# A change to a kernel

A Trainium2 kernel in raw Bass. Each change is traced through the code before it is run; then its result is given, and at the end why.

## The inputs

The reference program's inputs, by name, type and shape:

~~~text
x: float32 [16, 128, 256]
ctx_2048: float32 [16, 128, 256]
itok_BxS_0_1023: int32 [16, 128]
mask_BxS2_bk0: bool [16, 128]
L0_ffn_ln1_w: float32 [256]
L0_ffn_ln2_w: float32 [256]
L0_ffn_wq: float32 [256, 2048]
L0_ffn_wk: float32 [256, 2048]
L0_ffn_wv: float32 [256, 2048]
L0_ffn_wo: float32 [2048, 256]
L0_ffn_gate_w: float32 [16, 256]
L0_ffn_eg_w: float32 [16, 176, 256]
L0_ffn_eu_w: float32 [16, 176, 256]
L0_ffn_ed_w: float32 [16, 256, 176]
L0_ffn_sg_w: float32 [352, 256]
L0_ffn_su_w: float32 [352, 256]
L0_ffn_sd_w: float32 [256, 352]
L1_xattn_W_kvc: float32 [256, 64]
L1_xattn_W_dq: float32 [256, 96]
L1_xattn_W_uq: float32 [96, 2048]
L1_xattn_W_qr: float32 [96, 1024]
L1_xattn_W_uk: float32 [64, 2048]
L1_xattn_W_kr: float32 [64, 64]
L1_xattn_W_uv: float32 [64, 2048]
L1_xattn_W_o: float32 [2048, 256]
L1_ffn_gate_w: float32 [1024, 256]
L1_ffn_up_w: float32 [1024, 256]
L1_ffn_down_w: float32 [256, 1024]
~~~

## The kernel

This version passes the check below. Parts that the changes do not touch are left out, as marked.

~~~python
from contextlib import ExitStack
import concourse.bass as bass
from concourse import mybir
F32 = mybir.dt.float32
F32R = mybir.dt.float32r
I32 = mybir.dt.int32
U8 = mybir.dt.uint8
ALU = mybir.AluOpType
ACT = mybir.ActivationFunctionType
X_AXIS = mybir.AxisListType.X
ds = bass.ds
P = 128
BATCHES = 16
D = 256
KT = D // P
GROUP = 4
GROUPS = BATCHES // GROUP
GW = GROUP * P
# ... lines 19 to 25 left out
def constants_and_state(nc, ctx, ins):
    e = Env()
    def sb(name, shape, dt=F32):
        return ctx.enter_context(nc.sbuf_tensor(name, shape, dt))
    e.X = sb("X", [P, BATCHES, D])
# ... lines 31 to 46 left out
def phase_a(nc, e, ins, w, mw, fw):
    HALF_TILES = BATCHES // 2
    with ExitStack() as ctx:
        def sb(name, shape, dt=F32):
            return ctx.enter_context(nc.sbuf_tensor(f"a_{name}", shape, dt))
        def sem(name):
            return ctx.enter_context(nc.semaphore(f"a_{name}"))
        ctxn = sb("ctxn", [P, BATCHES, D])
# ... lines 55 to 62 left out
        xn = sb("xn", [P, 2, GROUP, D])
# ... lines 64 to 66 left out
        bank = [ctx.enter_context(nc.psum_tensor(f"a_bank{i}", [P, GW], F32)) for i in range(8)]
        xT_ps, sc_ps, pT_ps, av_ps = bank[0:2], bank[2:4], bank[6:8], bank[4:6]
        hT_ps = (bank[0:2], bank[2:4])
# ... lines 70 to 78 left out
        with nc.Block() as block:
# ... lines 80 to 108 left out
            def act_lnT(act, g):
# ... lines 110 to 112 left out
                for k in range(KT):
                    act.activation(lnT[:, g % 2, k], xT_ps[k][:], ACT.Copy, scale=float(D) ** -0.5).then_inc(lnT_out, 1)
# ... lines 115 to 156 left out
            def pe_turn_x(pe, g):
# ... lines 158 to 160 left out
                for k in range(KT):
                    for b in range(GROUP):
                        mm = pe.transpose(xT_ps[k][:, b * P:(b + 1) * P], xn[:, g % 2, b, k * P:(k + 1) * P], e.ident[:])
# ... lines 164 to 186 left out
            def pe_av(pe, g):
# ... lines 188 to 192 left out
                for b in range(GROUP):
                    mm = pe.matmul(av_ps[b // 2][:, (b % 2) * D:(b % 2 + 1) * D], probT[:, g % 2, b * P:(b + 1) * P],
# ... lines 195 to 214 left out
            def _(ve):
# ... lines 216 to 220 left out
                def statistics(half, last):
                    tiles = range(half * HALF_TILES, (half + 1) * HALF_TILES)
                    cols = slice(half * HALF_TILES, (half + 1) * HALF_TILES)
                    for t in tiles:
                        if last is not None and t % GROUP == 0:
# ... lines 226 to 237 left out
                def finish(g):
# ... lines 239 to 243 left out
                    for b in range(GROUP):
                        t = g * GROUP + b
                        done = ve.scalar_tensor_tensor(out=e.X[:, t], in0=av_ps[b // 2][:, (b % 2) * D:(b % 2 + 1) * D],
# ... lines 247 to 290 left out
def phase_attention(nc, e, ins, w, mw, fw):
# ... lines 292 to 295 left out
    with ExitStack() as ctx:
        def sb(name, shape, dt=F32):
            return ctx.enter_context(nc.sbuf_tensor(name, shape, dt))
        def sem(name):
            return ctx.enter_context(nc.semaphore(name))
# ... lines 301 to 309 left out
        ring = [ctx.enter_context(nc.psum_tensor(f"b_ring{i}", [P, GW], F32)) for i in range(RING)]
        sc_ps = [ctx.enter_context(nc.psum_tensor(f"b_sc{i}", [P, GW], F32)) for i in range(2)]
        wo_ps = [ctx.enter_context(nc.psum_tensor(f"b_wo{i}", [P, GW], F32)) for i in range(2)]
# ... lines 313 to 376 left out
        def pe_wo(pe, it, j):
# ... lines 378 to 384 left out
            for b in range(GROUP):
                for h in range(2):
                    mm = parts(pe, wo_ps[b // 2][:, (b % 2) * D:(b % 2 + 1) * D], ao_hi[:, h, b * P:(b + 1) * P],
# ... lines 388 to 460 left out
        def dve_pass(ve, it, first=False, last=False):
            for j in range(STEPS):
# ... lines 463 to 480 left out
                if chunk is not None:
# ... lines 482 to 486 left out
                if chunk is not None:
# ... lines 488 to 582 left out
class Norm:
    def __init__(self, nc, ctx, tag, stats, banks):
        def sb(name, shape, dt=F32):
            return ctx.enter_context(nc.sbuf_tensor(f"{tag}_{name}", shape, dt))
# ... lines 587 to 589 left out
        self.xn = sb("xn", [P, 2, GROUP, D])
        self.banks = banks
        self.depth = len(banks) // KT
        self.chain, self.stats_done, self.ready, self.turned, self.hi_done, self.lo_done = (
            ctx.enter_context(nc.semaphore(f"{tag}_{n}")) for n in ("chain", "stats_done", "ready", "turned", "hi", "lo"))
    def bank(self, g, k):
# ... lines 596 to 607 left out
    for half in range(2):
# ... lines 609 to 627 left out
def norm_low(ve, n, g, hi, lo, weight=None):
    for k in range(KT):
        ve.wait_ge(n.hi_done, KT * g + k + 1)
        if weight is None:
            ve.tensor_tensor(lo[:, k], n.bank(g, k)[:], hi[:, k].bitcast(F32), ALU.subtract).then_inc(n.lo_done, 1)
        else:
            ve.scalar_tensor_tensor(out=lo[:, k], in0=n.bank(g, k)[:], scalar=weight[:, k:k + 1], in1=hi[:, k].bitcast(F32),
                                    op0=ALU.mult, op1=ALU.subtract).then_inc(n.lo_done, 1)
def norm_tensor(pe, n, ident, g):
# ... lines 637 to 639 left out
    for k in range(KT):
        for b in range(GROUP):
            mm = pe.transpose(n.bank(g, k)[:, b * P:(b + 1) * P], n.xn[:, g % 2, b, k * P:(k + 1) * P], ident)
# ... lines 643 to 655 left out
def norm_high(act, n, g, hi, weight=None):
    act.wait_ge(n.turned, g + 1)
    for k in range(KT):
        scale = 1.0 if weight is None else weight[:, k:k + 1]
        act.activation(hi[:, k], n.bank(g, k)[:], ACT.Copy, scale=scale).then_inc(n.hi_done, 1)
# ... lines 661 to 673 left out
UP, DOWN, WCOLS = KT * P, 2 * KT * P, 2 * KT * P + D
class MoeWeights:
    def __init__(self, nc, ctx):
        def sb(name, shape, dt=F32):
            return ctx.enter_context(nc.sbuf_tensor(f"m_{name}", shape, dt))
        self.hi = sb("hi", [P, SLOTS, WCOLS], F32R)
        self.lo = sb("lo", [P, SLOTS, WCOLS], F32R)
def phase_moe(nc, e, ins, mw):
# ... lines 682 to 686 left out
    with ExitStack() as ctx:
        def sb(name, shape, dt=F32):
            return ctx.enter_context(nc.sbuf_tensor(name, shape, dt))
        def sem(name):
            return ctx.enter_context(nc.semaphore(name))
# ... lines 692 to 707 left out
        bank = [ctx.enter_context(nc.psum_tensor(f"m_bank{i}", [P, GW], F32)) for i in range(8)]
        g_ps, u_ps, o_ps = bank[0:2], bank[2:4], bank[6:8]
        cwT_ps = (bank[4], bank[5], bank[7], bank[6])
        nrm = Norm(nc, ctx, "m", e.stats, bank[0:4])
# ... lines 712 to 722 left out
        g_done, u_done, silu_done, gated_done, inner_done = (
            sem(n) for n in ("g_done", "u_done", "silu_done", "gated_done", "inner_done"))
# ... lines 725 to 762 left out
        def pe_logits(pe, g):
# ... lines 764 to 766 left out
            for t in range(g * GROUP, (g + 1) * GROUP):
                out = o_ps[0][:, t * 2 * EXPERTS:(t + 1) * 2 * EXPERTS]
                for k in range(KT):
                    for h in (hT_hi, hT_lo):
                        mm = pe.matmul(out, h[:, k, t * P:(t + 1) * P], gate_parts[:, k].rearrange("p a e -> p (a e)"),
                                       start=(t == 0 and k == 0 and h is hT_hi), stop=(k == KT - 1 and h is hT_lo),
# ... lines 773 to 775 left out
        def pe_gate_up(pe, it, i):
# ... lines 777 to 781 left out
            for base, out, done, free in ((0, g_ps[par], g_done, gated_done), (UP, u_ps[par], u_done, inner_done)):
# ... lines 783 to 789 left out
        def pe_down(pe, it, i):
# ... lines 791 to 796 left out
            for b in range(GROUP):
                c = slice(b * P, (b + 1) * P)
                mm = parts(pe, o_ps[b // 2][:, (b % 2) * D:(b % 2 + 1) * D], in_hi[:, i % RING, c], in_lo[:, i % RING, c],
# ... lines 800 to 803 left out
        def pe_pass(pe, it, first=False):
            for i in range(STEPS):
                if not (first and i < 2):
                    pe_gate_up(pe, it, i)
                if (before := lagging(it, i, first)) is not None:
                    pe_down(pe, *before)
        def act_silu(act, it, i):
            S = it * STEPS + i
            act.wait_ge(g_done, S + 1)
            act.activation(g_ps[i % 2][:], g_ps[i % 2][:], ACT.Silu).then_inc(silu_done, 1)
        def act_hi(act, it, i):
            S = it * STEPS + i
            act.wait_ge(inner_done, S + 1)
# ... lines 817 to 834 left out
        def ve_pass(ve, it, first=False, last=False):
            for i in range(STEPS):
# ... lines 837 to 839 left out
                ve.wait_ge(silu_done, S + 1)
                ve.tensor_tensor(gated[:, par], g_ps[par][:], spread_cw[:, j], ALU.mult).then_inc(gated_done, 1)
# ... lines 842 to 845 left out
                ve.tensor_tensor(inner[:, par], u_ps[par][:], gated[:, par], ALU.mult).then_inc(inner_done, 1)
                before = lagging(it, i, first)
                if before is not None and before[1] % SLOTS == SLOTS - 1:
# ... lines 849 to 981 left out
class LatentState:
    def __init__(self, nc, ctx):
        def sb(name, shape, dt=F32):
            return ctx.enter_context(nc.sbuf_tensor(f"l_{name}", shape, dt))
# ... lines 986 to 992 left out
        self.wv_hi = sb("wv_hi", [P, PAIRS, D], F32R)
        self.wv_lo = sb("wv_lo", [P, PAIRS, D], F32R)
        self.tab = sb("tab", [P, 6, P])
def phase_latent_prepare(nc, e, ins, z, qc_hi, qc_lo):
    with ExitStack() as ctx:
        def sb(name, shape, dt=F32):
            return ctx.enter_context(nc.sbuf_tensor(f"k_{name}", shape, dt))
        def sem(name):
            return ctx.enter_context(nc.semaphore(f"k_{name}"))
# ... lines 1002 to 1007 left out
        wo = sb("wo", [P, HEADS, D])
# ... lines 1009 to 1017 left out
        bank = [ctx.enter_context(nc.psum_tensor(f"k_bank{i}", [P, GW], F32)) for i in range(8)]
        qc_ps, absorbed_ps, kvT_ps, kv_ps, kr_ps, wv_ps = bank[2:4], bank[4:6], bank[4], bank[5], bank[6:8], bank[4:8]
        nrm = Norm(nc, ctx, "k", e.stats, bank[0:2])
# ... lines 1021 to 1074 left out
        def pe_outputs(pe):
# ... lines 1076 to 1079 left out
            for p in range(PAIRS):
                for odd in range(2):
                    mm = pe.matmul(wv_ps[p // 2][odd * KVC:(odd + 1) * KVC, (p % 2) * D:(p % 2 + 1) * D],
# ... lines 1083 to 1211 left out
def phase_latent_attention(nc, e, z, qc_hi, qc_lo, fn):
    AHEAD = 2
    with ExitStack() as ctx:
        def sb(name, shape, dt=F32):
            return ctx.enter_context(nc.sbuf_tensor(f"t_{name}", shape, dt))
        def sem(name):
            return ctx.enter_context(nc.semaphore(f"t_{name}"))
# ... lines 1219 to 1226 left out
        bank = [ctx.enter_context(nc.psum_tensor(f"t_bank{i}", [P, GW], F32)) for i in range(8)]
        b_ps, a_ps, pT_ps, sc_ps, wo_ps = bank[0], bank[1:3], bank[3], bank[4:6], bank[6:8]
# ... lines 1229 to 1274 left out
        def pe_turn(pe, it, i, h):
            S = it * PAIRS + i
            pe.wait_ge((norm_even, norm_odd)[h], S + 1)
            if h == 1:
                pe.wait_ge(pT_out, 2 * S + 1)
            elif not known_before(it, i, 1):
                pe.wait_ge(pT_out, 2 * S)
            for b in range(GROUP):
                mm = pe.transpose(pT_ps[:, b * P:(b + 1) * P], prob[:, i % 2, h, b], e.ident[:])
            mm.then_inc(pT_done, 1)
# ... lines 1285 to 1300 left out
        def pe_out(pe, it, i):
# ... lines 1302 to 1305 left out
            for b in range(GROUP):
                c = slice(b * P, (b + 1) * P)
                mm = parts(pe, wo_ps[b // 2][:, (b % 2) * D:(b % 2 + 1) * D], c_hi[:, i % 2, c], c_lo[:, i % 2, c],
                           z.wv_hi[:, i], z.wv_lo[:, i], start=(i == 0 and b % 2 == 0), stop=(i == PAIRS - 1))
            mm.then_inc(wo_done, 1)
        def pe_pass(pe, it, first=False, last=False):
            for i in range(PAIRS):
# ... lines 1313 to 1315 left out
                if before:
                    pe_turn(pe, *before, 0)
# ... lines 1318 to 1320 left out
                if before:
                    pe_turn(pe, *before, 1)
                if ahead:
                    pe_query(pe, *ahead, 1)
                if before:
                    pe_values(pe, *before, ahead=ahead is not None)
# ... lines 1327 to 1439 left out
        with nc.Block() as block:
# ... lines 1441 to 1472 left out
            def _(pe):
# ... lines 1474 to 1481 left out
                for h in range(2):
                    pe_turn(pe, GROUPS - 1, PAIRS - 1, h)
# ... lines 1484 to 1486 left out
FFN = 1024
# ... lines 1488 to 1494 left out
class Quantizer:
    def __init__(self, nc, ctx, tag, width, room=None):
        def sb(name, shape, dt=F32):
            return ctx.enter_context(nc.sbuf_tensor(f"{tag}_{name}", shape, dt))
# ... lines 1499 to 1501 left out
        if room is None:
            room = sb("room", [P, 2 * width])
        self.quot, self.magic = room[:, 0:width], room[:, width:2 * width]
        self.scaled, self.quotients, self.rounded, self.whole, self.restored, self.chain = (
            ctx.enter_context(nc.semaphore(f"{tag}_{s}"))
# ... lines 1507 to 1537 left out
class RawFfnWeights:
    CHUNKS = 6
    WIDTH = 1024
    def __init__(self, nc, ctx):
        self.raw = ctx.enter_context(nc.sbuf_tensor("fw_raw", [P, self.CHUNKS, self.WIDTH], F32))
        self.w_in = ctx.enter_context(nc.semaphore("fw_in"))
class FfnWeights:
    def __init__(self, nc, ctx):
        def sb(name, shape):
            return ctx.enter_context(nc.sbuf_tensor(f"f_{name}", shape, F32R))
        self.gu_hi, self.gu_lo = sb("gu_hi", [P, 2, KT, FFN]), sb("gu_lo", [P, 2, KT, FFN])
        self.down_hi, self.down_lo = sb("down_hi", [P, FFN // P, D]), sb("down_lo", [P, FFN // P, D])
class FfnNorm:
    def __init__(self, nc, ctx):
        def sb(name, shape):
            return ctx.enter_context(nc.sbuf_tensor(f"fn_{name}", shape, F32))
        self.mv = sb("mv", [P, BATCHES, 2])
        self.va, self.rs, self.nt, self.nu, self.shift = (sb(n, [P, BATCHES]) for n in ("va", "rs", "nt", "nu", "shift"))
        self.chain, self.ready = (ctx.enter_context(nc.semaphore(f"fn_{n}")) for n in ("chain", "ready"))
        self.links = 0
    def link(self, ve, instruction):
        self.links += 1
        instruction.then_inc(self.chain, 1)
        ve.wait_ge(self.chain, self.links)
    def aggregate(self, ve, stats, tiles):
        for t in tiles:
            last = ve.bn_aggr(self.mv[:, t], stats[:, t])
        self.link(ve, last)
    def invert(self, ve, c):
        va, rs, nt, nu, shift = (a[:, c] for a in (self.va, self.rs, self.nt, self.nu, self.shift))
        self.link(ve, ve.tensor_scalar(va, self.mv[:, c, 1], LN_EPS, None, ALU.add))
        rsqrt_steps(ve, lambda instruction: self.link(ve, instruction), va, rs, nt, nu)
        ve.scalar_tensor_tensor(out=shift, in0=self.mv[:, c, 0], scalar=-1.0, in1=rs, op0=ALU.mult,
                                op1=ALU.mult).then_inc(self.ready, 1)
class TileQuantizer:
    def __init__(self, nc, ctx, tag, width, over):
        def sb(name, shape, dt=F32):
            return ctx.enter_context(nc.sbuf_tensor(f"{tag}_{name}", shape, dt))
        n = width // BLOCK
        self.n = n
        self.top, self.scale, self.inverse = sb("top", [P, n]), sb("scale", [P, n]), sb("inverse", [P, n])
        self.quot, self.power = sb("quot", [P, width]), sb("power", [P, width])
        self.over = over if over is not None else sb("over", [P, width])[:]
        self.scaled, self.quotients, self.powers, self.magics, self.rounded, self.wholes, self.restored, self.chain = (
            ctx.enter_context(nc.semaphore(f"{tag}_{s}"))
            for s in ("scaled", "quotients", "powers", "magics", "rounded", "wholes", "restored", "chain"))
    def blocks(self, a):
        return a.rearrange("p (n w) -> p n w", w=BLOCK)
    def spread(self, a):
        return a.unsqueeze(2).broadcast_to([P, self.n, BLOCK])
    def ve_scales(self, ve, t, src):
        ve.tensor_reduce(self.top[:], self.blocks(src), X_AXIS, ALU.max, apply_absolute_value=True).then_inc(self.chain, 1)
        ve.wait_ge(self.chain, 2 * t + 1)
        if not (isinstance(t, int) and t == 0):
            ve.wait_ge(self.restored, t)
        ve.tensor_scalar(self.scale[:], self.top[:], 1.0 / FP8_MAX, FP8_EPS, ALU.mult, ALU.max).then_inc(self.chain, 1)
        ve.wait_ge(self.chain, 2 * t + 2)
        ve.reciprocal(self.inverse[:], self.scale[:]).then_inc(self.scaled, 1)
    def pool_quotient(self, pool, t, src):
        pool.wait_ge(self.scaled, t + 1)
        pool.tensor_tensor(self.blocks(self.quot[:]), self.blocks(src), self.spread(self.inverse[:]),
                           ALU.mult).then_inc(self.quotients, 1)
    def ve_power(self, ve, t):
        ve.wait_ge(self.quotients, t + 1)
        ve.tensor_single_scalar(self.power[:].bitcast(I32), self.quot[:].bitcast(I32), EXPONENT,
                                ALU.bitwise_and).then_inc(self.powers, 1)
    def act_magic(self, act, t, least):
        act.wait_ge(self.powers, t + 1)
        if not (isinstance(t, int) and t == 0):
            act.wait_ge(self.wholes, t)
        act.activation(self.over, self.power[:], ACT.Relu, scale=TO_EIGHTHS, bias=least[:, 0:1]).then_inc(self.magics, 1)
    def ve_round(self, ve, t):
        ve.wait_ge(self.magics, t + 1)
        ve.scalar_tensor_tensor(out=self.quot[:], in0=self.over, scalar=MAGIC_LEAST, in1=self.quot[:], op0=ALU.add,
                                op1=ALU.add).then_inc(self.rounded, 1)
    def ve_whole(self, ve, t):
        ve.wait_ge(self.rounded, t + 1)
        ve.scalar_tensor_tensor(out=self.quot[:], in0=self.quot[:], scalar=MAGIC_LEAST, in1=self.over, op0=ALU.subtract,
                                op1=ALU.subtract).then_inc(self.wholes, 1)
    def pool_restore(self, pool, t, out):
        pool.wait_ge(self.wholes, t + 1)
        pool.tensor_tensor(self.blocks(out), self.blocks(self.quot[:]), self.spread(self.scale[:]),
                           ALU.mult).then_inc(self.restored, 1)
def phase_ffn(nc, e, raw, w, fn, out):
    PASSES = BATCHES // 2
    with ExitStack() as ctx:
        def sb(name, shape, dt=F32):
            return ctx.enter_context(nc.sbuf_tensor(f"o_{name}", shape, dt))
        def sem(name):
            return ctx.enter_context(nc.semaphore(f"o_{name}"))
        least = sb("least", [P, 1])
        xn = sb("xn", [P, 2, D])
        xT_hi, xT_lo = sb("xT_hi", [P, 2, KT, P], F32R), sb("xT_lo", [P, 2, KT, P], F32R)
        act_out = sb("act_out", [P, FFN])
# ... lines 1632 to 1643 stand in the diff
        up_done, silu_done, inner_done = sem("up_done"), sem("silu_done"), sem("inner_done")
        i_turned, i_hid, i_lod, down_done, o_out, added, stored = (
            sem(n) for n in ("i_turned", "i_hid", "i_lod", "down_done", "o_out", "added", "stored"))
        def tile_of(x, t):
            return x[:, ds(t, 1)].rearrange("p a d -> p (a d)")
# ... lines 1649 to 1655 stand in the diff
                return t[0][:, c // 2, m, half:half + GW].rearrange("p (a b) -> p a b", a=GROUP)
            return t[1][:, 4 * m:4 * m + 4, (c - 4) * P:(c - 3) * P]
        his, los = (w.gu_hi, w.down_hi), (w.gu_lo, w.down_lo)
        def by_tile(a):
            return a.rearrange("p (a b) -> p a b", a=GROUP)
        def pe_weight(pe, c):
            if c >= 3:
                pe.wait_ge(w_lod, 2 * (c - 2))
            for m, ps in enumerate(weight_banks[c % 3]):
                for a in range(GROUP):
                    at = (a * KT + m) * P if c < 4 else (4 * m + a) * P
                    mm = pe.transpose(ps[:, a * P:(a + 1) * P], raw[:, c, at:at + P], e.ident[:])
            mm.then_inc(w_turned, 1)
        def act_weight(act, c):
            act.wait_ge(w_turned, c + 1)
            for m, ps in enumerate(weight_banks[c % 3]):
                act.activation(chunk_of(his, c, m), by_tile(ps), ACT.Copy).then_inc(w_hid, 1)
        def ve_weight(ve, c):
            for m, ps in enumerate(weight_banks[c % 3]):
                ve.wait_ge(w_hid, 2 * c + m + 1)
                ve.tensor_tensor(chunk_of(los, c, m), by_tile(ps), chunk_of(his, c, m).bitcast(F32), ALU.subtract).then_inc(w_lod, 1)
        def act_norm(act, t, par):
            if not known_below(t, 2):
                act.wait_ge(x_turned, t - 1)
            act.activation(xn[:, par], tile_of(e.X, t), ACT.Identity, scale=fn.rs[:, ds(t, 1)], bias=fn.shift[:, ds(t, 1)])\
                .then_inc(normed, 1)
        def ve_scales_x(ve, t, par):
            ve.wait_ge(normed, t + 1)
            qx.ve_scales(ve, t, xn[:, par])
        def pool_quotient_x(pool, t, par):
            qx.pool_quotient(pool, t, xn[:, par])
        def pool_restore_x(pool, t, par):
            qx.pool_restore(pool, t, xn[:, par])
        def pe_input(pe, t, par):
# ... lines 1690 to 1697 stand in the diff
        def act_input(act, t, par):
            act.wait_ge(x_turned, t + 1)
            if not known_below(t, 2):
                act.wait_ge(up_done, 2 * t - 2)
            act.activation(xT_hi[:, par].rearrange("p k c -> p (k c)"), xT_ps, ACT.Copy).then_inc(x_hid, 1)
        def ve_input(ve, t, par):
            ve.wait_ge(x_hid, t + 1)
            ve.tensor_tensor(xT_lo[:, par].rearrange("p k c -> p (k c)"), xT_ps,
                             xT_hi[:, par].rearrange("p k c -> p (k c)").bitcast(F32), ALU.subtract).then_inc(x_lod, 1)
        def pe_up(pe, t, par):
            pe.wait_ge(x_lod, t + 1)
            for half in range(2):
                cols = slice(half * GW, (half + 1) * GW)
# ... lines 1711 to 1725 stand in the diff
                act.wait_ge(up_done, 2 * t + half + 1)
                if not known_below(t, 1):
                    act.wait_ge(inner_done, 2 * t - 1 + half)
                act.activation(act_out[:, half * GW:(half + 1) * GW], g_ps[half][:], ACT.Silu).then_inc(silu_done, 1)
        def ve_inner(ve, t, par):
            if not known_below(t, 2):
                ve.wait_ge(i_turned, t - 1)
            for half in range(2):
                cols = slice(half * GW, (half + 1) * GW)
                ve.wait_ge(silu_done, 2 * t + half + 1)
                ve.tensor_tensor(inner[:, par, cols], u_ps[half][:], act_out[:, cols], ALU.mult).then_inc(inner_done, 1)
        def ve_scales_i(ve, t, par):
            ve.wait_ge(inner_done, 2 * t + 2)
            qi.ve_scales(ve, t, inner[:, par])
        def pool_quotient_i(pool, t, par):
# ... lines 1741 to 1752 stand in the diff
                    mm = pe.transpose(iT_ps[half][:, a * P:(a + 1) * P], inner[:, par, i * P:(i + 1) * P], e.ident[:])
            mm.then_inc(i_turned, 1)
        def act_turn(act, t):
            act.wait_ge(i_turned, t + 1)
            if not known_below(t, 1):
                act.wait_ge(down_done, t)
            for half in range(2):
                act.activation(iT_hi[:, 4 * half:4 * half + 4].rearrange("p a c -> p (a c)"), iT_ps[half][:], ACT.Copy).then_inc(i_hid, 1)
        def ve_turn(ve, t):
            for half in range(2):
                ve.wait_ge(i_hid, 2 * t + half + 1)
                ve.tensor_tensor(iT_lo[:, 4 * half:4 * half + 4].rearrange("p a c -> p (a c)"), iT_ps[half][:],
                                 iT_hi[:, 4 * half:4 * half + 4].rearrange("p a c -> p (a c)").bitcast(F32),
                                 ALU.subtract).then_inc(i_lod, 1)
        def pe_down(pe, t):
            if not known_below(t, 1):
                pe.wait_ge(o_out, t)
            else:
                pe.wait_ge(w_lod, 2 * CHUNKS)
            for i in range(FFN // P):
                if i % GROUP == 0:
                    pe.wait_ge(i_lod, 2 * t + i // GROUP + 1)
                mm = parts(pe, o_ps, iT_hi[:, i], iT_lo[:, i], w.down_hi[:, i], w.down_lo[:, i],
                           start=(i == 0), stop=(i == FFN // P - 1))
            mm.then_inc(down_done, 1)
        def act_result(act, t, par):
            act.wait_ge(down_done, t + 1)
            if not known_below(t, 2):
                act.wait_ge(added, t - 1)
            act.activation(o_sb[:, par], o_ps, ACT.Copy).then_inc(o_out, 1)
        def pool_add(pool, t, par):
            pool.wait_ge(o_out, t + 1)
            x = tile_of(e.X, t)
            pool.tensor_tensor(x, x, o_sb[:, par], ALU.add).then_inc(added, 1)
        def each(it):
            for par in range(2):
                t = 2 * it + par
                def tile(n, t=t):
                    return None if isinstance(t, int) and not 0 <= t + n < BATCHES else t + n
                yield par, tile
        def pe_pass(pe, it):
            for par, tile in each(it):
                pe_up(pe, tile(0), par)
                if tile(1) is not None:
                    pe_input(pe, tile(1), 1 - par)
# ... lines 1798 to 1804 stand in the diff
                if tile(1) is not None:
                    act_input(act, tile(1), 1 - par)
                if tile(2) is not None:
                    qx.act_magic(act, tile(2), least)
                if tile(3) is not None:
                    act_norm(act, tile(3), 1 - par)
                if tile(-1) is not None:
                    act_turn(act, tile(-1))
                qi.act_magic(act, tile(0), least)
                if tile(-2) is not None:
                    act_result(act, tile(-2), par)
        def ve_pass(ve, it):
            for par, tile in each(it):
                ve_inner(ve, tile(0), par)
                if tile(1) is not None:
                    ve_input(ve, tile(1), 1 - par)
                ve_scales_i(ve, tile(0), par)
                if tile(2) is not None:
                    qx.ve_power(ve, tile(2))
                if tile(-1) is not None:
                    ve_turn(ve, tile(-1))
                qi.ve_power(ve, tile(0))
                if tile(2) is not None:
                    qx.ve_round(ve, tile(2))
                    qx.ve_whole(ve, tile(2))
                if tile(3) is not None:
                    ve_scales_x(ve, tile(3), 1 - par)
                qi.ve_round(ve, tile(0))
                qi.ve_whole(ve, tile(0))
        def pool_pass(pool, it):
            for par, tile in each(it):
                qi_tile = tile(0)
                pool_quotient_i(pool, qi_tile, par)
                if tile(2) is not None:
                    pool_restore_x(pool, tile(2), par)
                if tile(3) is not None:
                    pool_quotient_x(pool, tile(3), 1 - par)
                if tile(-2) is not None:
                    pool_add(pool, tile(-2), par)
                pool_restore_i(pool, qi_tile, par)
        def passes(engine, one_pass):
            one_pass(engine, 0)
            one_pass(engine, 1)
            with engine.Fori(2, PASSES - 2) as it:
                one_pass(engine, it)
            one_pass(engine, PASSES - 2)
            one_pass(engine, PASSES - 1)
        with nc.Block() as block:
            @block.vector
            def _(ve):
                ve.memset(least[:], -MAGIC_LEAST).then_inc(least_set, 1)
                ve_scales_x(ve, 0, 0)
                ve_weight(ve, 0)
                qx.ve_power(ve, 0)
                ve_weight(ve, 1)
                qx.ve_round(ve, 0)
                qx.ve_whole(ve, 0)
                ve_scales_x(ve, 1, 1)
                ve_weight(ve, 2)
                ve_input(ve, 0, 0)
                qx.ve_power(ve, 1)
                ve_weight(ve, 3)
                qx.ve_round(ve, 1)
                qx.ve_whole(ve, 1)
                ve_weight(ve, 4)
                ve_scales_x(ve, 2, 0)
                ve_weight(ve, 5)
                for t in range(EARLY, BATCHES):
                    last = ve.bn_stats(e.stats[:, t], e.X[:, t])
                fn.link(ve, last)
                fn.aggregate(ve, e.stats, range(EARLY, BATCHES))
                fn.invert(ve, slice(EARLY, BATCHES))
                passes(ve, ve_pass)
                ve_turn(ve, BATCHES - 1)
            @block.gpsimd
            def _(pool):
                for t in range(2):
                    pool_quotient_x(pool, t, t)
                    pool_restore_x(pool, t, t)
                pool_quotient_x(pool, 2, 0)
# ... lines 1885 to 1888 left out
            def _(act):
# ... lines 1890 to 1895 left out
                qx.act_magic(act, 0, least)
                act_weight(act, 2)
                act_input(act, 0, 0)
                qx.act_magic(act, 1, least)
# ... lines 1900 to 1903 left out
                act.wait_ge(w_lod, 2 * CHUNKS)
# ... lines 1905 to 1910 left out
            def _(pe):
# ... lines 1912 to 1918 left out
                pe_turn(pe, BATCHES - 1, 1)
# ... lines 1920 to 1926 left out
def attention_state(nc, ctx):
    w = Env()
    def sb(name, shape, dt=F32):
        return ctx.enter_context(nc.sbuf_tensor(name, shape, dt))
    w.hT_hi = sb("hT_hi", [P, KT, BATCHES * P], F32R)
    w.hT_lo = sb("hT_lo", [P, KT, BATCHES * P], F32R)
    w.raw = sb("w_raw", [P, 2, 4, KT, D])
    w.hi = sb("w_hi", [P, 2, 4, KT, D], F32R)
    w.lo = sb("w_lo", [P, 2, 4, KT, D], F32R)
# ... lines 1936 to 1938 left out
def build_program(nc, ins, out):
    with ExitStack() as ctx:
# ... lines 1941 to 1943 left out
        with ExitStack() as c0:
            mw = MoeWeights(nc, c0)
            e.Y = c0.enter_context(nc.sbuf_tensor("Y", [P, BATCHES, D], F32))
# ... lines 1947 to 1951 left out
        with ExitStack() as c2:
            z = LatentState(nc, c2)
            qc_hi = c2.enter_context(nc.sbuf_tensor("qc_hi", [QC, BATCHES * P], F32R))
            qc_lo = c2.enter_context(nc.sbuf_tensor("qc_lo", [QC, BATCHES * P], F32R))
# ... lines 1956 to 1960 left out
def layouts(i):
# ... lines 1962 to 1964 left out
    fill = np.zeros((TILES * P - EXPERTS * EI - SI, D), np.float32)
    def rows(experts, shared):
        return np.concatenate([experts.reshape(EXPERTS * EI, D), shared, fill]).reshape(TILES, P, D)
# ... lines 1968 to 1971 left out
    wo = i["L0_ffn_wo"].reshape(PAIRS, 2, P, D).transpose(2, 0, 1, 3)
# ... lines 1973 to 1986 left out
    gate, up = (i[f"L1_ffn_{n}_w"].reshape(2, GROUP, P, D).transpose(2, 0, 1, 3).reshape(P, 2, GROUP * D)
                for n in ("gate", "up"))
    down = i["L1_ffn_down_w"].reshape(KT, P, FFN).transpose(1, 0, 2)
    return {
# ... lines 1991 to 1994 left out
        "w_o2": i["L1_xattn_W_o"].reshape(HEADS, HD, D).transpose(1, 0, 2),
# ... lines 1996 to 2007 left out
        "ctxT": i["ctx_2048"].reshape(-1, D).T,
# ... lines 2009 to 2012 left out
def kernel(**inputs):
# ... lines 2014 to 2018 left out
    arrays = {"in_" + k: _np.ascontiguousarray(v) for k, v in layouts({k: _np.asarray(v) for k, v in inputs.items()}).items()}
    ins = {k[3:]: nc.dram_tensor(k, v.shape, _mybir.dt.from_np(v.dtype), kind="ExternalInput").ap()
           for k, v in arrays.items()}
    out = nc.dram_tensor("out_x", (BATCHES, P, D), F32, kind="ExternalOutput").ap()
# ... lines 2023 to 2025 left out
~~~

## The check

Each version is built for the chip and then run in the instruction-level simulator with its race detector on. The run must end, and the outputs must be finite and agree with the reference within bounds. A version can fail by a data race, a semaphore race, a deadlock, NaN or inf, wrong values, a read of memory that it has not written, or a refusal by the build. The simulator fills memory that was never written with NaN and refuses most reads of bytes that still belong to an earlier tile.

## Change 1, to the kernel above

~~~diff
--- before.py
+++ after.py
@@ -1632,12 +1632,11 @@
         inner = sb("inner", [P, 2, FFN])
         iT_hi, iT_lo = sb("iT_hi", [P, FFN // P, P], F32R), sb("iT_lo", [P, FFN // P, P], F32R)
         o_sb = sb("o_sb", [P, 2, D])
-        bank = [ctx.enter_context(nc.psum_tensor(f"o_bank{i}", [P, GW], F32)) for i in range(6)]
-        over_ps = ctx.enter_context(nc.psum_tensor("o_over", [P, 2 * GW], F32))
-        g_ps, u_ps = (bank[0], bank[2]), (bank[1], bank[0])
+        bank = [ctx.enter_context(nc.psum_tensor(f"o_bank{i}", [P, GW], F32)) for i in range(8)]
+        g_ps, u_ps = (bank[0], bank[2]), (bank[1], bank[6])
         iT_ps, o_ps = bank[3:5], bank[5][:, 0:D]
-        xT_ps = iT_ps[0][:, 0:D]
-        qx, qi = TileQuantizer(nc, ctx, "ox", D, None), TileQuantizer(nc, ctx, "oi", FFN, over_ps[:])
+        xT_ps = bank[7][:, 0:D]
+        qx, qi = TileQuantizer(nc, ctx, "ox", D, None), TileQuantizer(nc, ctx, "oi", FFN, None)
         least_set, normed, x_turned, x_hid, x_lod = (
             sem(n) for n in ("least_set", "normed", "x_turned", "x_hid", "x_lod"))
         w_turned, w_hid, w_lod = (sem(n) for n in ("w_turned", "w_hid", "w_lod"))
@@ -1649,7 +1648,7 @@
         def known_below(t, n):
             return isinstance(t, int) and t < n
         CHUNKS = RawFfnWeights.CHUNKS
-        weight_banks = ((bank[0][:], bank[1][:]), (bank[2][:], bank[5][:]), (over_ps[:, 0:GW], over_ps[:, GW:2 * GW]))
+        weight_banks = ((bank[0][:], bank[1][:]), (bank[2][:], bank[5][:]), (bank[6][:], bank[7][:]))
         def chunk_of(t, c, m):
             if c < 4:
                 half = (c % 2) * GW
@@ -1690,8 +1689,6 @@
             pe.wait_ge(qx.restored, t + 1)
             if not known_below(t, 1):
                 pe.wait_ge(x_lod, t)
-            if not known_below(t, 3):
-                pe.wait_ge(i_lod, 2 * (t - 2))
             for k in range(KT):
                 mm = pe.transpose(xT_ps[:, k * P:(k + 1) * P], xn[:, par, k * P:(k + 1) * P], e.ident[:])
             mm.then_inc(x_turned, 1)
@@ -1711,15 +1708,11 @@
                 if known_below(t, 1):
                     pe.wait_ge(w_lod, 8 + 2 * half)
                 for a, ps in ((0, g_ps[half]), (1, u_ps[half])):
-                    if a == 0 and half == 0 and not known_below(t, 1):
-                        pe.wait_ge(inner_done, 2 * t)
-                    if a == 1 and half == 1:
-                        pe.wait_ge(silu_done, 2 * t + 1)
+                    if not known_below(t, 1):
+                        pe.wait_ge(silu_done if a == 0 else inner_done, 2 * t - 1 + half)
                     for k in range(KT):
                         mm = parts(pe, ps[:], xT_hi[:, par, k], xT_lo[:, par, k], w.gu_hi[:, a, k, cols], w.gu_lo[:, a, k, cols],
                                    start=(k == 0), stop=(k == KT - 1))
-                    if a == 0 and half == 0 and not known_below(t, 1):
-                        pe.wait_ge(silu_done, 2 * t)
                 mm.then_inc(up_done, 1)
         def act_silu(act, t, par):
             for half in range(2):
@@ -1741,12 +1734,10 @@
             qi.pool_quotient(pool, t, inner[:, par])
         def pool_restore_i(pool, t, par):
             qi.pool_restore(pool, t, inner[:, par])
-        def pe_turn(pe, t, par, inputs=None):
+        def pe_turn(pe, t, par):
             pe.wait_ge(qi.restored, t + 1)
             if not known_below(t, 1):
                 pe.wait_ge(i_lod, 2 * t)
-            if inputs is not None:
-                pe.wait_ge(x_lod, inputs)
             for half in range(2):
                 for a in range(GROUP):
                     i = half * GROUP + a
@@ -1798,7 +1789,7 @@
                 if tile(-2) is not None:
                     pe_down(pe, tile(-2))
                 if tile(-1) is not None:
-                    pe_turn(pe, tile(-1), 1 - par, inputs=None if tile(1) is None else tile(1) + 1)
+                    pe_turn(pe, tile(-1), 1 - par)
         def act_pass(act, it):
             for par, tile in each(it):
                 act_silu(act, tile(0), par)
~~~

### Trace

**Step 1. The diff, hunk by hunk.**
- Banks: `bank` grows from 6 to 8 and `over_ps` (two banks) goes. `u_ps[1]` moves from `bank[0]` to `bank[6]`, `xT_ps` from `bank[3]` to `bank[7][:, 0:D]`, and `qi.over` becomes an SBUF buffer.
- `weight_banks[2]` becomes banks 6 and 7.
- `pe_input`: the wait `i_lod, 2 * (t - 2)` goes.
- `pe_up`: three waits on `inner_done` and `silu_done` go. One wait for t ≥ 1 comes in, before each of g and u.
- `pe_turn`: the `inputs` argument and its `x_lod` wait go.
- `pe_pass`: the call loses that argument.

**Step 2. Space and operands.** PSUM was 6 banks plus a 2-bank tensor, and is now 8 banks of 2 KiB, so it still fills 16 KiB. SBUF grows by `over`, which is 1024 × 4 = 4 KiB per partition. The buffers printed for this phase sum to about 131 KiB with `e.X`, `raw` and the split weights. The full total cannot be formed, because some allocations are left out, but the growth is small. `act_magic` writes all of `self.over` before `ve_round` and `ve_whole` read it. Both now have two SBUF inputs starting at partition 0, which VectorE may read. Nothing here is refused.

**Step 3. Steady-state waits in `pe_up`.** The new line is `pe.wait_ge(silu_done if a == 0 else inner_done, 2 * t - 1 + half)`.
- t=1, half 0: `silu_done` ≥ 1 is the read of bank 0 by silu(0, 0), and `inner_done` ≥ 1 is the read of bank 1 by inner(0, 0).
- t=1, half 1: both ≥ 2, the reads of banks 2 and 6.
- t=5, half 1: both ≥ 10, which is tile 4's second half.
- t=15, half 0: ≥ 29, tile 14's first half.

Each accumulator now has its own bank, so the removed waits, which served the shared bank 0, have no remaining work. Between tiles this is sound. `act_silu` and `ve_inner` for tile t-1 need nothing that PE issues after `pe_up(t)` begins, so no cycle appears.

**Step 4. Steady-state input and turn.** `pe_input(t)` waits `x_lod` ≥ t. VectorE has then finished tile t-1's read of bank 7, and since that read waits `x_hid`, ACT's read is finished too. `pe_turn(t)` waits `i_lod` ≥ 2t for banks 3 and 4, which no longer hold the input. The removed cross waits covered only the shared bank 3. They close for tile-to-tile traffic.

**Step 5. First use of bank 6 as an accumulator.** Who used bank 6 last? `pe_weight(pe, 5)` transposes into `weight_banks[2]`, with m=0 in bank 6 and m=1 in bank 7. ACT then reads each (`w_hid` 11 and 12) and VectorE reads each (`w_lod` 11 and 12, since each chunk adds two).

For t=0 the new `silu_done`/`inner_done` wait is skipped. What remains is `pe.wait_ge(x_lod, t + 1)` and `pe.wait_ge(w_lod, 8 + 2 * half)`.
- Half 0: ≥ 8, chunks 0 to 3 done. Banks 0 and 1 were last used by chunk 3, so this suffices.
- Half 1: ≥ 10, chunks 0 to 4 done. Bank 2 was last used by chunk 4, so g is safe.
- Half 1, a=1: the target is `bank[6]`, last used by chunk 5, m=0. It needs `w_lod` ≥ 11 and has only 10.

Does another wait close it? `x_lod` ≥ 1 comes from `ve_input(ve, 0, 0)`, which VectorE issues before `ve_weight(ve, 3)`. It says nothing of chunk 5. In VectorE's order `ve_weight(ve, 5)` also follows `ve_scales_x(ve, 2, 0)`, so there is a stretch between `w_lod` = 10 and 11. ACT's `act.wait_ge(w_lod, 2 * CHUNKS)` orders ACT alone. PE's order places its own write after its transposes, but not after ACT's and VectorE's reads of them.

The old target, bank 0, needed no chunk 5 count. The u matmuls of half 1 can therefore overwrite bank 6 while `act_weight(act, 5)` or `ve_weight(ve, 5)` reads it.

**Step 6. Could the omitted PE prologue close this?** Lines 1912 to 1918 are left out. The first printed PE wait for all chunks is in `pe_down`: `else: pe.wait_ge(w_lod, 2 * CHUNKS)` at t=0. It is called in `pe_pass` for `tile(-2)`, so it first runs with the third tile, after `pe_up(0)`. No printed line supplies `w_lod` ≥ 11 on PE before the u matmuls of half 1 in `pe_up(0)`, and the diff adds none there.

**Step 7. First use of bank 7 by the inputs.** `pe_input(pe, 0, 0)` writes bank 7 and waits only `qx.restored` ≥ 1. The `x_lod` wait is skipped at t=0. `restored` = 1 depends on `ve_whole(ve, 0)`, which VectorE issues before `ve_weight(ve, 2)`, so it does not show that chunk 2's m=1 has been read from bank 7.

The possible positions of that input on PE:
- Before `pe_weight(2)`: that call has no wait for c < 3 and overwrites the input.
- Between chunks 2 and 5: the input may overwrite chunk 2, and `pe_weight(5)` waits only `w_lod` ≥ 6. VectorE reaches 6 before `ve_input(0)`, so chunk 5 may overwrite the input.
- After chunk 5: the input overwrites chunk 5 unread.

No position among the printed waits is ordered.

**Step 8. The second input, independent of that position.** `pe_pass` at t=0 calls `pe_up(0)` and then `pe_input(pe, 1, 1)`. Its waits are `qx.restored` ≥ 2 and `x_lod` ≥ 1. VectorE issues `ve_whole(1)` before `ve_weight(4)`, so `restored` = 2 does not cover chunk 5, m=1 in bank 7, which needs `w_lod` ≥ 12. `pe_up(0)` raised the known count only to 10. This is another unordered write against the reads of bank 7.

**Step 9. What such an overlap means.** The Trainium skill's PSUM page says that a TensorE write and a ScalarE or VectorE access on one bank and quadrant at once raise `PSUM_COLLISION`. These operands cover all 128 partitions, so the quadrants coincide. The same bytes overlap as well: columns 0 to 511 of bank 6, and 0 to 255 of bank 7.

**Step 10. Weighing.** Steady-state waits hold and no cycle of waits was found. The start-up handover of banks 6 and 7 from weight splitting to matmul and input use has no ordering in the printed lines. The count of 10 against the needed 11 stands on every schedule as a missing order. Wrong values could follow, but a race detector should meet the unordered pair first. The only reserve is a wait hidden in the omitted PE prologue. The forecast is a data race on PSUM.

Verdict before the run: it fails with a data race (chance of passing: 5 in 100).

### Result

The version failed with a data race.

~~~text
PsumBankConflict: PSUM bank conflict (core 0): PE WRITE(o_bank7) and the earlier Activation READ(o_bank7) both use PSUM bank 7, partitions 0-31, and nothing orders them: the earlier instruction is Activation instruction #1211 and engine PE is only synchronized with Activation instructions through #1209.
Prior Instruction I-13024 : ACT Activation out=[dt.float32r@f_gu_hi_set+3072:[[4096, 128], [1, 512]]] in=[dt.float32@o_bank7_set:[[512, 128], [1, 512]], 0, 1, 0] func=ActivationFunctionType.Copy  update:S[o_w_hid]++1
Current Instruction I-13366 :  PE Matmult wait:S[ox_restored]>=1 out=[dt.float32@o_bank7_set:[[512, 128], [1, 128]]] in=[dt.float32@ident_set:[[128, 128], [1, 128]], dt.float32@o_xn_set:[[512, 128], [1, 128]]] start_tensor_calc=True stop_tensor_calc=True is_transpose=True tile_size=(128, 128) tile_position=(0, 0) 
~~~

## Trying a fix

Step 7 found it: `ox_restored` >= 1 marks `pe_input(pe, 0, 0)`. Activation #1211 writes `f_gu_hi` at 3072 = 2048 + 1024, so it is chunk 2, m=1, reading `o_bank7`; PE knows Activation only through #1209. Moving chunks 2 and 5 to banks 3 and 4 also cures steps 5 and 8.

~~~diff
--- before.py
+++ after.py
@@ -1649,5 +1649,5 @@
             return isinstance(t, int) and t < n
         CHUNKS = RawFfnWeights.CHUNKS
-        weight_banks = ((bank[0][:], bank[1][:]), (bank[2][:], bank[5][:]), (bank[6][:], bank[7][:]))
+        weight_banks = ((bank[0][:], bank[1][:]), (bank[2][:], bank[5][:]), (bank[3][:], bank[4][:]))
         def chunk_of(t, c, m):
             if c < 4:
~~~

Banks 6 and 7 now serve only `u_ps[1]` and the input. Banks 3 and 4 pass to `pe_turn(0)`, which waits `qi.restored` >= 1; that follows `qi.wholes` 1, which VectorE issues after `ve_weight(ve, 5)`, itself behind `w_hid` 12. Chunk 5 still waits `w_lod` >= 6 for chunk 2. No wait or space is added, and the steady-state waits recount cleanly. The left-out prologue and a second fault behind the first are the remaining risks. Chance of passing: 93 in 100.

The patched version passed the check.

The run confirms that the patched version passes the check; it was not run on a chip. The patch cures the fault: banks 6 and 7 have no weight tenant left to hand over, and the order that banks 3 and 4 need already stands in the printed waits. It adds no wait. It gives up one line of the change, the place of chunks 2 and 5 in banks 6 and 7, so the weights share banks with `iT_ps` at start-up.

## Why change 1 failed

The deciding rule comes from the message and the PSUM page: two engines that share a bank and quadrant need an order between them. At t=0 `restored` ≥ 1 reaches back only to work issued before weight chunk 2 on both VectorE and ACT.

In the starting kernel placement protected these lines: the inputs lay in `iT_ps[0]`, bank 3, and chunk 2 in `over_ps`.

A chip could be harmed: by the PSUM page simultaneous accesses raise `PSUM_COLLISION`, and an early transpose would overwrite unread weights.

The trace in hindsight. The forecast was right. Step 7 decided it: its middle case, input after chunk 2 and before chunk 5, is the reported pair. The message settles that position, which the left-out PE prologue hid.

Step 3 is false where it says "the removed waits, which served the shared bank 0": `inner_done, 2 * t` also covered bank 1, and the late `silu_done, 2 * t` covered bank 2 for the next g. The new waits take over both, so its conclusion stands.

By the printed waits, steps 5 and 8 name further races in banks 6 and 7. They were not reported, since the check stopped earlier, and step 6 leaned on the omitted prologue, so the run does not confirm them. The patched version has neither, because no weights pass through those banks.

To carry over. When PSUM banks are reassigned, check each bank's start-up use as well as its steady loop: for a first write that skips its reuse wait, see whether the waits it does make, directly or through other engines, order it after the last use of the bank's previous tenant.
